# A change to a kernel

A Trainium2 kernel in raw Bass. Each change is traced through the code before it is run; then its result is given, and at the end why.

## The inputs

From the reference program:

~~~python
kernel_name = 'mk_conv_preact_d1_conv_nhwc128_6d1b78'
_drawn_inputs = setup_inputs
def setup_inputs(seed: int = 0):
    np.random.seed(seed)
    _w = jnp.asarray
    def _rec_inputs():
        import jax
        import jax.numpy as jnp
        _gk = jax.random.key(seed)
        x = -0.000125 + 0.9999 * jax.random.normal(jax.random.fold_in(_gk, 1), (16, 64, 256, 128), jnp.float32)
        return x
    x = _rec_inputs()
    def _L0_conv_setup():
        import jax, jax.numpy as jnp
        import numpy as np
        NUM_HEAD = 2
        key = jax.random.key(seed)
        k1, k2, k3 = jax.random.split(key, 3)
        B, G, L, C = (16, 64, 256, 128)
        x = jax.random.normal(k1, (B, G, L, C), dtype=jnp.float32)
        W_qkv = jax.random.normal(k2, (3 * C, C), dtype=jnp.float32) * C ** (-0.5)
        b_qkv = jax.random.normal(k3, (3 * C,), dtype=jnp.float32) * 0.02
        return {'x': x, 'W_qkv': W_qkv, 'b_qkv': b_qkv}
    _L0_conv_all = _L0_conv_setup()
    _L0_conv_in = {k: v for k, v in _L0_conv_all.items() if k in ('W_qkv', 'b_qkv', )}
    del _L0_conv_all
    return {
        "x": x,
        "L0_conv_W_qkv": _L0_conv_in["W_qkv"],
        "L0_conv_b_qkv": _L0_conv_in["b_qkv"],
    }
def setup_inputs(seed=0):
    import zlib
    import numpy as np
    out = dict(_drawn_inputs(seed))
    spreads = {}
    factors = {}
    for name, (base, spread) in spreads.items():
        noise = np.random.default_rng([zlib.crc32(name.encode()), seed]).standard_normal(out[name].shape)
        drawn = base * np.exp(spread * noise) if base else spread * noise
        out[name] = jnp.asarray(drawn.astype(out[name].dtype))
    for name, factor in factors.items():
        out[name] = (out[name] * factor).astype(out[name].dtype)
    return out
~~~

## The kernel

This version passes the check below. Lines that stand in the diff are not repeated here, as marked.

~~~python
import math
from contextlib import ExitStack
import concourse.bass as bass
from concourse import mybir
F32 = mybir.dt.float32
F32R = mybir.dt.float32r
F16 = mybir.dt.float16
I32 = mybir.dt.int32
ALU = mybir.AluOpType
ACT = mybir.ActivationFunctionType
AX = mybir.AxisListType
P = 128
UNROLL = 4
P_SCALE = 2.0 ** 15
V_TOP = 2.0 ** 14
EPS = 1e-5
def groupnorm_attention(nc: bass.Bass, x: bass.AP, w: bass.AP, b: bass.AP, out: bass.AP):
    IMAGES, ROWS, TOK, C = x.shape
    HEADS, GROUPS = 2, 32
    HC = C // HEADS
    GC = C // GROUPS
    J = TOK // P
    BLOCKS = IMAGES * ROWS
    LAST = BLOCKS - 1
    SCALE = 1.0 / math.sqrt(C)
# ... lines 26 to 42 stand in the diff
        def bank(name):
            return ctx.enter_context(nc.psum_tensor(name, [P, 512], F32))
        def sem(name):
# ... lines 46 to 78 stand in the diff
        st = sb("st", [P, 6, GROUPS])
        dev = sb("dev", [P, GROUPS, 2])
        wide = sb("wide", [P, 2, GROUPS, GC])
        norm = sb("norm", [P, 2, 2])
        mean_of = sb("mean_of", [P, P])
        var_of = sb("var_of", [P, P])
# ... lines 85 to 118 stand in the diff
        stat_mm = sem("stat_mm")
        w_loaded = sem("w_loaded")
# ... lines 121 to 150 stand in the diff
                sp.dma_start(b_in[:, t:t + 1], b[t * P:(t + 1) * P].rearrange("(d a) -> d a", a=1)).then_inc(w_loaded, 16)
# ... lines 152 to 300 stand in the diff
                if part == 0:
                    pe.wait_ge(stat_step, n + MEANS_READY)
                    pe.matmul(o_bank[:, STAT_AT:STAT_AT + GROUPS], mean_of[:, :], st[:, 0, :],
                              start=True, stop=True).then_inc(stat_mm, 1)
                elif part == 1:
                    pe.wait_ge(stat_step, n + SQUARES_READY)
                    pe.matmul(o_bank[:, STAT_AT:STAT_AT + GROUPS], var_of[:, :], st[:, 3, :], start=True, stop=True)
                    pe.transpose(o_bank[:, STAT_AT + GROUPS:STAT_AT + GROUPS + P],
                                 wide[:, 0, :, :].rearrange("p g c -> p (g c)"), ident[:, :]).then_inc(stat_mm, 1)
                else:
# ... lines 311 to 433 stand in the diff
                             ).then_inc(bn_done, 1)
            def measure_first(part, group):
                ins = dve.bn_stats(first_bn[:, group, 2 * part:2 * part + 2, :].rearrange("p a b -> p (a b)"),
                                   image[:, 0, part * LB:(part + 1) * LB, :].rearrange(
                                       "p r (j c) -> p (r j) c", j=J)[:, :, group * GC:(group + 1) * GC])
                if part == LOADS - 1:
                    ins.then_inc(bn_done, 1)
            def statistics(n, images, par, k, parts, bn, dev):
                if k > 1:
                    dve.wait_ge(stat_step, n + (k - 1))
                if k == 1:
                    dve.wait_ge(bn_done, (images + 1) * GROUPS)
                    ins = dve.tensor_reduce(st[:, 0, :], bn[:, :, :, 1], AX.X, ALU.add)
                elif k == 2:
                    dve.wait_ge(stat_mm, images * 3 + 1)
                    ins = dve.tensor_scalar(st[:, 1, :], o_bank[:, STAT_AT:STAT_AT + GROUPS], 2.0 / parts, None, ALU.mult)
                elif k == 3:
                    ins = dve.tensor_tensor(dev[:, :, :], bn[:, :, :, 1],
                                            st[:, 1, :].unsqueeze(2).broadcast_to([P, GROUPS, parts]), ALU.subtract)
                elif k == 4:
                    ins = dve.tensor_tensor(dev[:, :, :], dev[:, :, :], dev[:, :, :], ALU.mult)
                elif k == 5:
                    ins = dve.scalar_tensor_tensor(out=dev[:, :, :], in0=dev[:, :, :], scalar=HALF_COUNT * 2.0 / parts,
                                                   in1=bn[:, :, :, 2], op0=ALU.mult, op1=ALU.add)
                elif k == 6:
                    ins = dve.tensor_reduce(st[:, 3, :], dev[:, :, :], AX.X, ALU.add)
                elif k == 7:
                    ins = dve.tensor_scalar(wide[:, 0, :, :], st[:, 1, :].unsqueeze(2).broadcast_to([P, GROUPS, GC]),
                                            -1.0, None, ALU.mult)
                elif k == 8:
                    dve.wait_ge(stat_mm, images * 3 + 2)
                    ins = dve.tensor_scalar(st[:, 4, :], o_bank[:, STAT_AT:STAT_AT + GROUPS], EPS, None, ALU.add)
                elif k == 9:
                    ins = dve.tensor_copy(norm[:, par, 0:1], o_bank[:, STAT_AT + GROUPS:STAT_AT + GROUPS + 1])
                elif k == 10:
                    ins = dve.tensor_scalar(st[:, 2, :].bitcast(I32), st[:, 4, :].bitcast(I32), 1, None,
                                            ALU.logical_shift_right)
                elif k == 11:
                    ins = dve.tensor_scalar(st[:, 5, :].bitcast(I32), st[:, 2, :].bitcast(I32), -1.0,
                                            float(0x5F3759DF), ALU.mult, ALU.add)
                elif k in (12, 15, 18):
                    ins = dve.tensor_tensor(st[:, 2, :], st[:, 5, :], st[:, 5, :], ALU.mult)
                elif k in (13, 16, 19):
                    ins = dve.scalar_tensor_tensor(out=st[:, 2, :], in0=st[:, 2, :], scalar=-0.5,
                                                   in1=st[:, 4, :], op0=ALU.mult, op1=ALU.mult)
                elif k in (14, 17, 20):
                    ins = dve.scalar_tensor_tensor(out=st[:, 5, :], in0=st[:, 2, :], scalar=1.5,
                                                   in1=st[:, 5, :], op0=ALU.add, op1=ALU.mult)
                elif k == 21:
                    ins = dve.tensor_copy(wide[:, 1, :, :], st[:, 5, :].unsqueeze(2).broadcast_to([P, GROUPS, GC]))
# ... lines 484 to 497 stand in the diff
                n[0] += 1
# ... lines 499 to 527 stand in the diff
                    measure_first(part, group)
# ... lines 529 to 587 stand in the diff
            pool.wait_ge(const_done, 3)
            pool.affine_select(out=ident[:, :], in_=ident[:, :], compare_op=ALU.not_equal, fill=1.0, base=0,
                               pattern=[[-1, P]], channel_multiplier=1).then_inc(const_done, 1)
# ... lines 591 to 601 stand in the diff
    import numpy as _np
    import concourse.bacc as _bacc
    from concourse import mybir as _mybir
    from concourse.bass_utils import run_bass_kernel_spmd as _run
    nc = _bacc.Bacc("TRN2", target_bir_lowering=False, num_devices=1)
    arrays, args = {}, []
    for name in _INS:
        a = _np.ascontiguousarray(inputs[name])
        arrays[f"in_{name}_dram"] = a
        args.append(nc.dram_tensor(f"in_{name}_dram", a.shape, _mybir.dt.from_np(a.dtype), kind="ExternalInput").ap())
    shape = inputs["x"].shape
    args.append(nc.dram_tensor("out_0_dram", shape, _mybir.dt.float32, kind="ExternalOutput").ap())
    groupnorm_attention(nc, *args)
    r = _run(nc, [arrays], core_ids=[0])
    return r.results[0]["out_0_dram"]
~~~

## The check

Each version is built for the chip and then run in the instruction-level simulator with its race detector on. The run must end, and the outputs must be finite and agree with the reference within bounds. A version can fail by a data race, a semaphore race, a deadlock, NaN or inf, wrong values, a read of memory that it has not written, or a refusal by the build. The simulator fills memory that was never written with NaN and refuses most reads of bytes that still belong to an earlier tile.

## Change 1, to the kernel above

~~~diff
--- before.py
+++ after.py
@@ -26,17 +26,18 @@
     NORM_COUNT = ROWS * TOK * GC
     HALF_COUNT = ROWS * J * GC // 2
     assert C == P and J == 2 and ROWS * J * GC == 512 and BLOCKS % UNROLL == 0
-    PAIRS = ROWS // 2
     FINISH = 12
     STATS_FROM = ROWS - FINISH - GROUPS
     assert STATS_FROM % UNROLL == 0 and FINISH % UNROLL == 0
     X_AHEAD = 2
-    MEASURE = "measure"
+    MEASURE, LOAD = "measure", "load"
     LOADS = 4
-    assert LOADS * UNROLL <= STATS_FROM
     LB = ROWS // LOADS
+    SETTLE = UNROLL
+    assert SETTLE + LOADS * UNROLL <= STATS_FROM
+    QK, PAIR = HEADS * J * TOK, HEADS * J * J
     x_img = x.rearrange("n r (p j) c -> n p r (j c)", j=J)
-    out_pairs = out.rearrange("n (k r) (p j) c -> (n k) p r (j c)", r=2, j=J)
+    out_rows = out.rearrange("n r (p j) c -> (n r) p (j c)", j=J)
     with ExitStack() as ctx:
         def sb(name, shape, dt=F32):
             return ctx.enter_context(nc.sbuf_tensor(name, shape, dt))
@@ -46,33 +47,31 @@
             return ctx.enter_context(nc.semaphore(name))
         image = sb("image", [P, 2, ROWS, J * C])
         x_ring = sb("x_ring", [P, 4, J * C])
-        xb_ring = sb("xb_ring", [P, 4, J * C])
         y_ring = sb("y_ring", [P, 4, J * C])
-        xc_hi = sb("xc_hi", [P, 2, TOK], F32R)
-        xc_lo = sb("xc_lo", [P, 2, TOK], F32R)
-        qk_hi = sb("qk_hi", [P, 2, 2, TOK], F32R)
-        qk_lo = sb("qk_lo", [P, 2, 2, TOK], F32R)
-        prob = sb("prob", [P, 2, HEADS, J, TOK])
-        p_hi = sb("p_hi", [P, 2, HEADS, J * TOK], F16)
-        p_lo = sb("p_lo", [P, 2, HEADS, J * TOK], F16)
-        v_full = sb("v_full", [P, 2, J, HEADS, HC])
+        xc = sb("xc", [P, 4, TOK])
+        qk = sb("qk", [P, 2, 2, TOK])
+        prob = sb("prob", [P, 2, QK])
+        p_hi = sb("p_hi", [P, 2, QK], F16)
+        p_lo = sb("p_lo", [P, 2, QK], F16)
+        pt_hi = sb("pt_hi", [P, 4, PAIR, P], F16)
+        pt_lo = sb("pt_lo", [P, 4, PAIR, P], F16)
         v_hi = sb("v_hi", [P, 4, J, HEADS, HC + 1], F16)
         v_lo = sb("v_lo", [P, 4, J, HEADS, HC + 1], F16)
         neg_max = sb("neg_max", [P, 2, HEADS, J])
         rsum = sb("rsum", [P, 2, J * HEADS])
         o_norm = sb("o_norm", [P, 2, J * HEADS, HC])
-        o_back = sb("o_back", [P, 2, J * HEADS * HC])
         ident = sb("ident", [P, P])
         w_in = sb("w_in", [P, 3, C])
         b_in = sb("b_in", [P, 3])
         w_t = sb("w_t", [P, 3, C])
-        w_norm = sb("w_norm", [P, 3, C])
-        w_hi = sb("w_hi", [P, 2, 3, C], F32R)
-        w_lo = sb("w_lo", [P, 2, 3, C], F32R)
-        v_bound = sb("v_bound", [P, 4])
+        w_norm = sb("w_norm", [P, 2, 3, C])
+        bound = sb("bound", [P, 3])
+        v_scale = sb("v_scale", [P, 4])
         spread = sb("spread", [P, 2, P])
-        v_back = sb("v_back", [P, J, C])
-        v_bias = sb("v_bias", [P, J, C])
+        vb_row = sb("vb_row", [P, C])
+        vb_hi = sb("vb_hi", [P, C], F16)
+        vb_split = sb("vb_split", [P, C], F16)
+        half_ones = sb("half_ones", [P, P], F16)
         bn = sb("bn", [P, GROUPS, 2, 3])
         first_bn = sb("first_bn", [P, GROUPS, 2 * LOADS, 3])
         first_dev = sb("first_dev", [P, GROUPS, 2 * LOADS])
@@ -85,34 +84,30 @@
         xt_bank = bank("xt_bank")
         qk_bank = bank("qk_bank")
         v_bank = bank("v_bank")
-        s_bank = [bank(f"s_bank{h}") for h in range(HEADS)]
-        t_bank = [bank(f"t_bank{h}") for h in range(HEADS)]
+        s_bank = [[bank(f"s_bank{m}{h}") for h in range(HEADS)] for m in range(2)]
         o_bank = bank("o_bank")
         o_view = o_bank[:, 0:J * HEADS * (HC + 1)].rearrange("p (a c) -> p a c", c=HC + 1)
         first_in = [sem(f"first_in{i}") for i in range(LOADS)]
         loaded = [sem(f"loaded{i}") for i in range(2)]
         ring_in = [sem(f"ring_in{i}") for i in range(2)]
         stored = [sem(f"stored{i}") for i in range(2)]
+        hi_in = [sem(f"hi_in{i}") for i in range(2)]
+        lo_in = [sem(f"lo_in{i}") for i in range(2)]
         xt_done = sem("xt_done")
-        xhi_done = sem("xhi_done")
-        xlo_done = sem("xlo_done")
-        xb_done = sem("xb_done")
+        xc_done = sem("xc_done")
         qk_done = sem("qk_done")
-        qkhi_done = sem("qkhi_done")
-        qklo_done = sem("qklo_done")
+        qkc_done = sem("qkc_done")
         v_done = sem("v_done")
         vhi_done = sem("vhi_done")
         vlo_done = sem("vlo_done")
         s_done = sem("s_done")
         max_done = [sem(f"max_done{h}") for h in range(HEADS)]
-        exp_done = [sem(f"exp_done{h}") for h in range(HEADS)]
-        t_done = [sem(f"t_done{h}") for h in range(HEADS)]
-        phi_done = [sem(f"phi_done{h}") for h in range(HEADS)]
-        plo_done = [sem(f"plo_done{h}") for h in range(HEADS)]
+        exp_done = sem("exp_done")
+        phi_done = sem("phi_done")
+        plo_done = sem("plo_done")
         pv_done = sem("pv_done")
         rsum_done = sem("rsum_done")
         o_done = sem("o_done")
-        back_done = sem("back_done")
         y_done = sem("y_done")
         bn_done = sem("bn_done")
         stat_step = sem("stat_step")
@@ -121,30 +116,93 @@
         const_done = sem("const_done")
         setup_dve = sem("setup_dve")
         setup_pe = sem("setup_pe")
-        STAT_STEPS = 25
+        waited = sem("waited")
+        STAT_STEPS = 23
         MEANS_READY, SQUARES_READY, RSTD_READY = 1, 7, 21
         STAT_AT = J * HEADS * (HC + 1)
         STAT_MM_AT = (0, 2, 6)
         STAT_OPS_AT = {0: ((1,),), 1: ((2,), (3,), (4,), (5,)), 2: ((6,), (7,)), 3: ((8, 9), (10,), (11,), (12,)),
                        4: ((13,), (14,), (15,), (16,)), 5: ((17,), (18,), (19,), (20,)), 6: ((21,),),
-                       7: ((22,), (23,), (24,), (25,))}
+                       7: ((22,), (23,))}
         block = ctx.enter_context(nc.Block())
         def known_below(base, n):
             return isinstance(base, int) and base < n
+        def landed(base, v):
+            return base * 8 + 16 * (v // 2 + 1)
+        def wait_apart(eng, what, count):
+            eng.wait_ge(what, count).then_inc(waited, 1)
+        def schedule(eng, order, share=None):
+            def step(base, first_row, u, par, row=None, what=None):
+                def run(lead, stage, *head):
+                    v = u + lead
+                    if isinstance(base, int) and not 0 <= base + v <= LAST:
+                        return
+                    if row is None:
+                        at = (par, first_row + v)
+                    else:
+                        at = (par if 0 <= row + lead < ROWS else 1 - par, (row + lead) % ROWS)
+                    stage(*head, base, v, at)
+                def next_image(place):
+                    if what is not None and (place == MEASURE) == (what[0] == MEASURE):
+                        share(base, u, par, what, place)
+                order(run, next_image)
+            def run_image(img, par, first, last):
+                g = img * ROWS
+                start = SETTLE
+                if first:
+                    start = 2 * UNROLL
+                    for i in range(-2 * UNROLL, start):
+                        step(i // UNROLL * UNROLL, i // UNROLL * UNROLL, i % UNROLL, par, None,
+                             (LOAD, img + 1, 0) if i == UNROLL else None)
+                else:
+                    for i in range(SETTLE):
+                        step(g + i // UNROLL * UNROLL, 0, i % UNROLL, par, i)
+                with eng.Fori(0, (STATS_FROM - start) // UNROLL) as t:
+                    for u in range(UNROLL):
+                        step(t * UNROLL + g + start, t * UNROLL + start, u, par, None,
+                             (LOAD, img + 1, t + (start - SETTLE) // UNROLL) if u == 0 and not last else None)
+                with eng.Fori(0, GROUPS // UNROLL) as t:
+                    for u in range(UNROLL):
+                        step(t * UNROLL + g + STATS_FROM, t * UNROLL + STATS_FROM, u, par, None,
+                             None if last else (MEASURE, img + 1, t * UNROLL + u))
+                for i in range(FINISH):
+                    row = ROWS - FINISH + i
+                    step(g + row // UNROLL * UNROLL, 0, row % UNROLL, par, row,
+                         None if last else ("finish", img + 1, i))
+                if last:
+                    for i in range(2 * UNROLL):
+                        step(g + ROWS + i // UNROLL * UNROLL, 0, i % UNROLL, par, ROWS + i)
+            run_image(0, 0, True, False)
+            with eng.Fori(0, IMAGES // 2 - 1) as q:
+                for s in range(2):
+                    run_image(q * 2 + (1 + s), 1 - s, False, False)
+            run_image(IMAGES - 1, (IMAGES - 1) % 2, False, True)
         @block.sync
         def _(sp):
-            def load_image(img, part, parity):
-                rows = bass.ds(part * LB, LB)
-                sp.dma_start(image[:, parity, rows, :], x_img[img, :, rows, :]).then_inc(loaded[parity], 16)
-            def refill(g0, row0, parity, k):
-                if not known_below(g0, UNROLL):
-                    sp.wait_ge(xt_done, g0 + (2 * k + 2 - 4))
-                    sp.wait_ge(xb_done, g0 + (2 * k + 2 - 4))
-                sp.dma_start(x_ring[:, 2 * k:2 * k + 2, :],
-                             image[:, parity, bass.ds(row0 + 2 * k, 2), :]).then_inc(ring_in[k], 16)
-            def store(g0, pair0, k):
-                sp.wait_ge(y_done, g0 + (2 * k + 2))
-                sp.dma_start(out_pairs[bass.ds(pair0 + k, 1)].rearrange("a p r c -> (a p) r c"),
+            def refill(base, v, at):
+                par, row = at
+                if v % 2:
+                    return
+                k = v % 4 // 2
+                if known_below(base, 2 - v):
+                    sp.wait_ge(first_in[0], 16)
+                if not known_below(base, 4 - v):
+                    sp.wait_ge(xt_done, base + (v - 2))
+                sp.dma_start(x_ring[:, 2 * k:2 * k + 2, :], image[:, par, bass.ds(row, 2), :]).then_inc(ring_in[k], 16)
+            def transpose_high(base, v, at):
+                if not known_below(base, 4 - v):
+                    wait_apart(sp, pv_done, base + (v - 3))
+                wait_apart(sp, phi_done, base + (v + 1))
+                sp.dma_start_transpose(pt_hi[:, v % 4, :, :], p_hi[:, v % 2, :]).then_inc(hi_in[v % 2], 16)
+            def transpose_low(base, v, at):
+                wait_apart(sp, plo_done, base + (v + 1))
+                sp.dma_start_transpose(pt_lo[:, v % 4, :, :], p_lo[:, v % 2, :]).then_inc(lo_in[v % 2], 16)
+            def store(base, v, at):
+                if v % 2:
+                    return
+                k = v % 4 // 2
+                sp.wait_ge(y_done, base + (v + 2))
+                sp.dma_start(out_rows[bass.ds(base + v, 2)].rearrange("r p c -> p r c"),
                              y_ring[:, 2 * k:2 * k + 2, :]).then_inc(stored[k], 16)
             sp.dma_start(w_in[:, :, :], w.rearrange("(t d) c -> d t c", d=P)).then_inc(w_loaded, 16)
             for t in range(3):
@@ -152,149 +210,65 @@
             for part in range(LOADS):
                 sp.dma_start(image[:, 0, part * LB:(part + 1) * LB, :],
                              x_img[0, :, part * LB:(part + 1) * LB, :]).then_inc(first_in[part], 16)
-            def run_image(img, par, is_first, is_last):
-                g = img * ROWS
-                if is_first:
-                    sp.wait_ge(first_in[0], 16)
-                    assert 2 * UNROLL <= LB
-                    refill(0, 0, par, 0)
-                    refill(0, 0, par, 1)
-                def loop(t):
-                    for k in range(2):
-                        refill(t * UNROLL + g + UNROLL, t * UNROLL + UNROLL, par, k)
-                        if not known_below(t, 1) or not is_first:
-                            store(t * UNROLL + g - UNROLL, t * 2 + img * PAIRS - 2, k)
-                loop(0)
-                start = 1
-                if not is_last:
-                    if not is_first:
-                        for k in range(2):
-                            sp.wait_ge(ring_in[k], 4 * g)
-                    load_image(img + 1, 0, 1 - par)
-                    with sp.Fori(start, LOADS) as t:
-                        loop(t)
-                        load_image(img + 1, t, 1 - par)
-                    start = LOADS
-                with sp.Fori(0, ROWS // UNROLL - 1 - start) as t:
-                    loop(t + start)
-                for k in range(2):
-                    if not is_last:
-                        refill(g + ROWS, 0, 1 - par, k)
-                    store(g + (ROWS - 2 * UNROLL), img * PAIRS + (PAIRS - 4), k)
-                if is_last:
-                    for k in range(2):
-                        store(g + (ROWS - UNROLL), img * PAIRS + (PAIRS - 2), k)
-            run_image(0, 0, True, False)
-            with sp.Fori(0, IMAGES // 2 - 1) as q:
-                for s in range(2):
-                    run_image(q * 2 + (1 + s), 1 - s, False, False)
-            run_image(IMAGES - 1, (IMAGES - 1) % 2, False, True)
+            def order(run, next_image):
+                run(-2, transpose_low)
+                run(+5, refill)
+                run(-6, store)
+                run(-1, transpose_high)
+            schedule(sp, order)
             for k in range(2):
                 sp.wait_ge(stored[k], 16 * BLOCKS // 4)
-        def schedule(eng, order, share=None):
-            def step(base, u, par, row=None, what=None):
-                def run(lead, stage, *head):
-                    v = u + lead
-                    if isinstance(base, int) and not 0 <= base + v <= LAST:
-                        return
-                    stage(*head, base, v, par if row is None or 0 <= row + lead < ROWS else 1 - par)
-                def next_image(place):
-                    if what is not None and (place == MEASURE) == (what[0] == MEASURE):
-                        share(base, u, par, what, place)
-                order(run, next_image)
-            def run_image(img, par, first, last):
-                g = img * ROWS
-                start = 0
-                if first:
-                    start = 2 * UNROLL
-                    for i in range(-UNROLL, start):
-                        step(i // UNROLL * UNROLL, i % UNROLL, par)
-                with eng.Fori(0, (STATS_FROM - start) // UNROLL) as t:
-                    for u in range(UNROLL):
-                        step(t * UNROLL + g + start, u, par)
-                with eng.Fori(0, GROUPS // UNROLL) as t:
-                    for u in range(UNROLL):
-                        step(t * UNROLL + g + STATS_FROM, u, par, None,
-                             None if last else (MEASURE, img + 1, t * UNROLL + u))
-                for i in range(FINISH):
-                    row = ROWS - FINISH + i
-                    step(g + row // UNROLL * UNROLL, row % UNROLL, par, row, None if last else ("finish", img + 1, i))
-                if last:
-                    for u in range(UNROLL):
-                        step(g + ROWS, u, par)
-            run_image(0, 0, True, False)
-            with eng.Fori(0, IMAGES // 2 - 1) as q:
-                for s in range(2):
-                    run_image(q * 2 + (1 + s), 1 - s, False, False)
-            run_image(IMAGES - 1, (IMAGES - 1) % 2, False, True)
-        def split(base, v):
-            return base + v // UNROLL * UNROLL, v % UNROLL
         @block.tensor
         def _(pe):
-            def x_transpose(base, v, par):
-                g, m = split(base, v)
-                pe.wait_ge(ring_in[m // 2], 4 * g + 16)
+            def x_transpose(base, v, at):
+                m = v % 4
+                pe.wait_ge(ring_in[m // 2], base * 4 + 16 * (v // 4 + 1))
                 if not known_below(base, 1 - v):
-                    pe.wait_ge(xlo_done, base + v)
+                    pe.wait_ge(xc_done, base + v)
                 for j in range(J):
                     mm = pe.transpose(xt_bank[:, j * P:(j + 1) * P], x_ring[:, m, j * C:(j + 1) * C], ident[:, :])
                 mm.then_inc(xt_done, 1)
-            def project_qk(base, v, par):
-                pe.wait_ge(xlo_done, base + (v + 1))
+            def project_qk(base, v, at):
+                pe.wait_ge(xc_done, base + (v + 1))
                 if not known_below(base, 1 - v):
-                    pe.wait_ge(qklo_done, base + v)
-                m = v % 2
+                    pe.wait_ge(qkc_done, base + v)
                 for t in range(2):
-                    o = qk_bank[:, t * TOK:(t + 1) * TOK]
-                    pe.matmul(o, w_lo[:, par, t, :], xc_hi[:, m, :], start=True, stop=False)
-                    pe.matmul(o, w_hi[:, par, t, :], xc_lo[:, m, :], start=False, stop=False)
-                    mm = pe.matmul(o, w_hi[:, par, t, :], xc_hi[:, m, :], start=False, stop=True)
+                    mm = pe.matmul(qk_bank[:, t * TOK:(t + 1) * TOK], w_norm[:, at[0], t, :], xc[:, v % 4, :],
+                                   start=True, stop=True)
                 mm.then_inc(qk_done, 1)
-            def project_v(base, v, par):
+            def project_v(base, v, at):
                 if not known_below(base, 1 - v):
-                    pe.wait_ge(vhi_done, base + v)
-                m = v % 2
+                    pe.wait_ge(vlo_done, base + v)
+                pe.matmul(v_bank[:, 0:J * C], half_ones[:, :], vb_split[:, :].unsqueeze(1).broadcast_to([P, J, C]),
+                          start=True, stop=False)
                 for j in range(J):
-                    o = v_bank[:, j * C:(j + 1) * C]
-                    c = slice(j * P, (j + 1) * P)
-                    pe.matmul(o, xc_lo[:, m, c], w_hi[:, par, 2, :], start=True, stop=False)
-                    pe.matmul(o, xc_hi[:, m, c], w_lo[:, par, 2, :], start=False, stop=False)
-                    mm = pe.matmul(o, xc_hi[:, m, c], w_hi[:, par, 2, :], start=False, stop=True)
+                    mm = pe.matmul(v_bank[:, j * C:(j + 1) * C], xc[:, v % 4, j * P:(j + 1) * P],
+                                   w_norm[:, at[0], 2, :], start=False, stop=(j == J - 1))
                 mm.then_inc(v_done, 1)
-            def scores(base, v, par):
-                pe.wait_ge(qklo_done, base + (v + 1))
-                if not known_below(base, 1 - v):
-                    for h in range(HEADS):
-                        pe.wait_ge(exp_done[h], base + v)
+            def scores(base, v, at):
+                pe.wait_ge(qkc_done, base + (v + 1))
+                if not known_below(base, 2 - v):
+                    pe.wait_ge(exp_done, base + (v - 1))
                 m = v % 2
                 for a in range(J):
-                    for n, (q, k) in enumerate(((qk_lo, qk_hi), (qk_hi, qk_lo), (qk_hi, qk_hi))):
-                        for h in range(HEADS):
-                            c = slice(h * HC, (h + 1) * HC)
-                            mm = pe.matmul(s_bank[h][:, a * TOK:(a + 1) * TOK], q[c, m, 0, a * P:(a + 1) * P],
-                                           k[c, m, 1, :], start=(n == 0), stop=(n == 2))
+                    for h in range(HEADS):
+                        c = slice(h * HC, (h + 1) * HC)
+                        mm = pe.matmul(s_bank[m][h][:, a * TOK:(a + 1) * TOK], qk[c, m, 0, a * P:(a + 1) * P],
+                                       qk[c, m, 1, :], start=True, stop=True)
                 mm.then_inc(s_done, 1)
-            def p_transpose(h, base, v, par):
-                pe.wait_ge(exp_done[h], base + (v + 1))
-                if not known_below(base, 1 - v):
-                    pe.wait_ge(plo_done[h], base + v)
-                for j in range(J):
-                    for a in range(J):
-                        mm = pe.transpose(t_bank[h][:, j * TOK + a * P:j * TOK + (a + 1) * P],
-                                          prob[:, v % 2, h, a, j * P:(j + 1) * P], ident[:, :])
-                mm.then_inc(t_done[h], 1)
-            def values(base, v, par):
+            def values(base, v, at):
+                pe.wait_ge(hi_in[v % 2], landed(base, v))
+                pe.wait_ge(lo_in[v % 2], landed(base, v))
                 pe.wait_ge(vlo_done, base + (v + 1))
                 if not known_below(base, 1 - v):
                     pe.wait_ge(o_done, base + v)
-                m = v % 2
+                m = v % 4
                 for h in range(HEADS):
-                    pe.wait_ge(plo_done[h], base + (v + 1))
                     for a in range(J):
                         for j in range(J):
-                            c = slice(j * TOK + a * P, j * TOK + (a + 1) * P)
-                            for n, (pp, vv) in enumerate(((p_lo, v_hi), (p_hi, v_lo), (p_hi, v_hi))):
-                                mm = pe.matmul(o_view[:, a * HEADS + h, :], pp[:, m, h, c], vv[:, v % 4, j, h, :],
+                            i = (h * J + a) * J + j
+                            for n, (pp, vv) in enumerate(((pt_lo, v_hi), (pt_hi, v_lo), (pt_hi, v_hi))):
+                                mm = pe.matmul(o_view[:, a * HEADS + h, :], pp[:, m, i, :], vv[:, m, j, h, :],
                                                start=(j == 0 and n == 0), stop=(j == J - 1 and n == 2))
                 mm.then_inc(pv_done, 1)
             def statistics(n, part):
@@ -311,123 +285,112 @@
                     pe.wait_ge(stat_step, n + RSTD_READY)
                     pe.transpose(o_bank[:, STAT_AT:STAT_AT + P],
                                  wide[:, 1, :, :].rearrange("p g c -> p (g c)"), ident[:, :]).then_inc(stat_mm, 1)
-            pe.wait_ge(const_done, 12)
-            pe.wait_ge(setup_dve, 9)
+            pe.wait_ge(const_done, 13)
+            pe.wait_ge(setup_dve, 5)
             for t in range(3):
-                pe.transpose(s_bank[0][:, t * P:(t + 1) * P], w_in[:, t, :], ident[:, :])
+                pe.transpose(s_bank[0][0][:, t * P:(t + 1) * P], w_in[:, t, :], ident[:, :])
             for i in range(2):
-                mm = pe.transpose(s_bank[1][:, i * P:(i + 1) * P], spread[:, i, :], ident[:, :])
+                mm = pe.transpose(s_bank[0][1][:, i * P:(i + 1) * P], spread[:, i, :], ident[:, :])
             mm.then_inc(setup_pe, 1)
             for part in range(3):
                 statistics(0, part)
             pe.wait_ge(stat_step, STAT_STEPS)
-            def share(base, u, par, what, pos):
-                if what[2] in STAT_MM_AT:
-                    pe.wait_ge(o_done, base + (u - 2))
+            def share(base, u, par, what, place):
+                if what[0] == "finish" and what[2] in STAT_MM_AT:
+                    pe.wait_ge(o_done, base + (u - 3))
                     statistics(what[1] * STAT_STEPS, STAT_MM_AT.index(what[2]))
             def order(run, next_image):
+                run(0, scores)
                 run(+1, project_qk)
-                run(-1, p_transpose, 0)
-                run(0, scores)
-                run(-1, p_transpose, 1)
-                run(+1, project_v)
+                run(0, project_v)
                 next_image(0)
-                run(-2, values)
+                run(-3, values)
                 run(+3, x_transpose)
             schedule(pe, order, share)
         @block.scalar
         def _(act):
-            def x_high(base, v, par):
-                m = v % 2
+            def x_copy(base, v, at):
                 act.wait_ge(xt_done, base + (v + 1))
-                if not known_below(base, 2 - v):
-                    act.wait_ge(v_done, base + (v - 1))
-                act.activation(xc_hi[:, m, :], xt_bank[:, 0:TOK], ACT.Identity,
-                               bias=norm[:, par, 0:1]).then_inc(xhi_done, 1)
-            def qk_high(base, v, par):
-                m = v % 2
+                if not known_below(base, 4 - v):
+                    act.wait_ge(v_done, base + (v - 3))
+                act.activation(xc[:, v % 4, :], xt_bank[:, 0:TOK], ACT.Identity,
+                               bias=norm[:, at[0], 0:1]).then_inc(xc_done, 1)
+            def qk_copy(base, v, at):
                 act.wait_ge(qk_done, base + (v + 1))
                 if not known_below(base, 2 - v):
                     act.wait_ge(s_done, base + (v - 1))
                 for t in range(2):
-                    ins = act.activation(qk_hi[:, m, t, :], qk_bank[:, t * TOK:(t + 1) * TOK], ACT.Identity,
+                    ins = act.activation(qk[:, v % 2, t, :], qk_bank[:, t * TOK:(t + 1) * TOK], ACT.Identity,
                                          bias=b_in[:, t:t + 1])
-                ins.then_inc(qkhi_done, 1)
-            def v_high(base, v, par):
+                ins.then_inc(qkc_done, 1)
+            def v_high(base, v, at):
                 act.wait_ge(v_done, base + (v + 1))
                 if not known_below(base, 4 - v):
                     act.wait_ge(pv_done, base + (v - 3))
-                bank_view = v_bank[:, 0:J * C].rearrange("p (j h c) -> p j h c", j=J, h=HEADS)
-                if not known_below(base, 2 - v):
-                    act.wait_ge(vlo_done, base + (v - 1))
-                act.activation(v_full[:, v % 2, :, :, :], bank_view, ACT.Copy)
-                act.activation(v_hi[:, v % 4, :, :, 0:HC], bank_view, ACT.Copy).then_inc(vhi_done, 1)
-            def exponent(h, base, v, par):
+                act.activation(v_hi[:, v % 4, :, :, 0:HC],
+                               v_bank[:, 0:J * C].rearrange("p (j h c) -> p j h c", j=J, h=HEADS),
+                               ACT.Copy).then_inc(vhi_done, 1)
+            def exponent(h, base, v, at):
                 m = v % 2
                 act.wait_ge(max_done[h], base + (v + 1))
-                if not known_below(base, 2 - v):
-                    act.wait_ge(t_done[h], base + (v - 1))
+                if h == 0 and not known_below(base, 2 - v):
+                    act.wait_ge(plo_done, base + (v - 1))
                 for a in range(J):
-                    ins = act.activation(prob[:, m, h, a, :], s_bank[h][:, a * TOK:(a + 1) * TOK], ACT.Exp,
+                    c = (h * J + a) * TOK
+                    ins = act.activation(prob[:, m, c:c + TOK], s_bank[m][h][:, a * TOK:(a + 1) * TOK], ACT.Exp,
                                          bias=neg_max[:, m, h, a:a + 1])
-                ins.then_inc(exp_done[h], 1)
-            def p_high(h, base, v, par):
-                act.wait_ge(t_done[h], base + (v + 1))
-                if not known_below(base, 2 - v):
-                    act.wait_ge(pv_done, base + (v - 1))
-                act.activation(p_hi[:, v % 2, h, :], t_bank[h][:, :], ACT.Copy,
-                               scale=P_SCALE).then_inc(phi_done[h], 1)
-            act.wait_ge(setup_dve, 13)
-            def share(base, u, par, what, pos):
-                if what[2] == FINISH - X_AHEAD:
+                if h == HEADS - 1:
+                    ins.then_inc(exp_done, 1)
+            act.wait_ge(setup_dve, 16)
+            def share(base, u, par, what, place):
+                if what[0] == LOAD:
+                    part = what[2]
+                    if not isinstance(what[1], int) or what[1] > 1:
+                        act.wait_ge(y_done, (what[1] - 1) * ROWS)
+                    rows = bass.ds(part * LB, LB)
+                    act.dma_start(image[:, 1 - par, rows, :], x_img[what[1], :, rows, :]).then_inc(loaded[1 - par], 16)
+                elif what[0] == "finish" and what[2] == FINISH - X_AHEAD:
                     act.wait_ge(stat_step, (what[1] + 1) * STAT_STEPS)
             def order(run, next_image):
                 next_image(0)
-                run(+2, x_high)
-                run(+1, qk_high)
+                run(-1, exponent, 0)
+                run(-1, exponent, 1)
+                run(+2, x_copy)
+                run(+1, qk_copy)
                 run(0, v_high)
-                run(-1, p_high, 0)
-                run(-1, p_high, 1)
-                run(0, exponent, 0)
-                run(0, exponent, 1)
             schedule(act, order, share)
         @block.vector
         def _(dve):
-            def x_low(base, v, par):
-                m = v % 2
-                dve.wait_ge(xhi_done, base + (v + 1))
-                dve.scalar_tensor_tensor(out=xc_lo[:, m, :], in0=xt_bank[:, 0:TOK], scalar=norm[:, par, 0:1],
-                                         in1=xc_hi[:, m, :].bitcast(F32), op0=ALU.add,
-                                         op1=ALU.subtract).then_inc(xlo_done, 1)
-            def qk_low(base, v, par):
-                m = v % 2
-                dve.wait_ge(qkhi_done, base + (v + 1))
-                for t in range(2):
-                    ins = dve.scalar_tensor_tensor(out=qk_lo[:, m, t, :], in0=qk_bank[:, t * TOK:(t + 1) * TOK],
-                                                   scalar=b_in[:, t:t + 1], in1=qk_hi[:, m, t, :].bitcast(F32),
-                                                   op0=ALU.add, op1=ALU.subtract)
-                ins.then_inc(qklo_done, 1)
-            def row_max(h, base, v, par):
+            def row_max(h, base, v, at):
                 m = v % 2
                 dve.wait_ge(s_done, base + (v + 1))
-                dve.tensor_reduce(neg_max[:, m, h, :], s_bank[h][:, :].rearrange("p (a k) -> p a k", a=J),
+                if not known_below(base, 2 - v):
+                    dve.wait_ge(exp_done, base + (v - 1))
+                dve.tensor_reduce(neg_max[:, m, h, :], s_bank[m][h][:, :].rearrange("p (a k) -> p a k", a=J),
                                   AX.X, ALU.max, negate=True).then_inc(max_done[h], 1)
-            def p_low(h, base, v, par):
-                dve.wait_ge(phi_done[h], base + (v + 1))
-                dve.scalar_tensor_tensor(out=p_lo[:, v % 2, h, :], in0=t_bank[h][:, :], scalar=P_SCALE,
-                                         in1=p_hi[:, v % 2, h, :], op0=ALU.mult,
-                                         op1=ALU.subtract).then_inc(plo_done[h], 1)
-            def sums(base, v, par):
+            def p_low(base, v, at):
+                dve.wait_ge(phi_done, base + (v + 1))
+                if not known_below(base, 2 - v):
+                    dve.wait_ge(lo_in[v % 2], landed(base, v - 2))
+                dve.scalar_tensor_tensor(out=p_lo[:, v % 2, :], in0=prob[:, v % 2, :], scalar=P_SCALE,
+                                         in1=p_hi[:, v % 2, :], op0=ALU.mult,
+                                         op1=ALU.subtract).then_inc(plo_done, 1)
+            def v_low(base, v, at):
+                dve.wait_ge(vhi_done, base + (v + 1))
+                dve.tensor_tensor(v_lo[:, v % 4, :, :, 0:HC],
+                                  v_bank[:, 0:J * C].rearrange("p (j h c) -> p j h c", j=J, h=HEADS),
+                                  v_hi[:, v % 4, :, :, 0:HC], ALU.subtract).then_inc(vlo_done, 1)
+            def sums(base, v, at):
                 dve.wait_ge(pv_done, base + (v + 1))
                 dve.reciprocal(rsum[:, v % 2, :], o_view[:, :, HC]).then_inc(rsum_done, 1)
-            def divide(base, v, par):
+            def divide(base, v, at):
                 m = v % 2
                 dve.wait_ge(rsum_done, base + (v + 1))
                 if not known_below(base, 2 - v):
-                    dve.wait_ge(back_done, base + (v - 1))
-                dve.tensor_tensor(o_norm[:, m, :, :], o_view[:, :, 0:HC],
-                                  rsum[:, m, :].unsqueeze(2).broadcast_to([P, J * HEADS, HC]),
-                                  ALU.mult).then_inc(o_done, 1)
+                    dve.wait_ge(y_done, base + (v - 1))
+                dve.scalar_tensor_tensor(out=o_norm[:, m, :, :], in0=o_view[:, :, 0:HC], scalar=v_scale[:, 2:3],
+                                         in1=rsum[:, m, :].unsqueeze(2).broadcast_to([P, J * HEADS, HC]),
+                                         op0=ALU.mult, op1=ALU.mult).then_inc(o_done, 1)
             def measure(group, par):
                 dve.bn_stats(bn[:, bass.ds(group, 1), :, :].rearrange("p g a b -> p (g a b)"),
                              image[:, par, :, :].rearrange("p r (j c) -> p (r j) c", j=J)[:, :, bass.ds(group * GC, GC)]
@@ -484,14 +447,9 @@
                 elif k == 22:
                     dve.wait_ge(stat_mm, images * 3 + 3)
                     ins = dve.tensor_copy(norm[:, par, 1:2], o_bank[:, STAT_AT:STAT_AT + 1])
-                elif k == 23:
-                    ins = dve.tensor_scalar(w_norm[:, :, :], w_t[:, :, :], norm[:, par, 1:2], None, ALU.mult)
-                elif k == 24:
-                    ins = dve.tensor_copy(w_hi[:, par, :, :], w_norm[:, :, :])
                 else:
                     assert k == STAT_STEPS
-                    ins = dve.tensor_tensor(w_lo[:, par, :, :], w_norm[:, :, :], w_hi[:, par, :, :].bitcast(F32),
-                                            ALU.subtract)
+                    ins = dve.tensor_scalar(w_norm[:, par, :, :], w_t[:, :, :], norm[:, par, 1:2], None, ALU.mult)
                 ins.then_inc(stat_step, 1)
             n = [0]
             def chain(ins):
@@ -499,29 +457,29 @@
                 ins.then_inc(setup_dve, 1)
                 dve.wait_ge(setup_dve, n[0])
             dve.wait_ge(w_loaded, 64)
-            dve.tensor_reduce(v_bound[:, 0:1], w_in[:, 2, :], AX.X, ALU.add, apply_absolute_value=True)\
-                .then_inc(setup_dve, 1)
-            n[0] += 1
             chain(dve.tensor_scalar(w_in[:, 0, :], w_in[:, 0, :], SCALE, None, ALU.mult))
-            chain(dve.tensor_scalar(v_bound[:, 1:2], v_bound[:, 0:1], math.sqrt(NORM_COUNT), 2.0 ** -60,
-                                    ALU.mult, ALU.max))
-            chain(dve.tensor_scalar(v_bound[:, 2:3].bitcast(I32), v_bound[:, 1:2].bitcast(I32), 0x7F800000, None,
-                                    ALU.bitwise_and))
-            chain(dve.tensor_scalar(v_bound[:, 2:3], v_bound[:, 2:3], 1.0 / V_TOP, None, ALU.mult))
-            chain(dve.reciprocal(v_bound[:, 3:4], v_bound[:, 2:3]))
-            chain(dve.tensor_scalar(w_in[:, 2, :], w_in[:, 2, :], v_bound[:, 3:4], None, ALU.mult))
+            dve.tensor_reduce(bound[:, 0:1], w_in[:, 2, :], AX.X, ALU.add, apply_absolute_value=True)
+            chain(dve.tensor_reduce(bound[:, 1:2], b_in[:, 2:3], AX.X, ALU.add, apply_absolute_value=True))
+            chain(dve.tensor_scalar(bound[:, 2:3], bound[:, 0:1], math.sqrt(NORM_COUNT), bound[:, 1:2],
+                                    ALU.mult, ALU.add))
             dve.wait_ge(const_done, 4)
-            chain(dve.tensor_scalar(spread[:, 0, :], mean_of[:, :], 0.0, v_bound[:, 2:3], ALU.mult, ALU.add))
+            chain(dve.tensor_scalar(spread[:, 0, :], mean_of[:, :], 0.0, bound[:, 2:3], ALU.mult, ALU.add))
             chain(dve.tensor_scalar(spread[:, 1, :], mean_of[:, :], 0.0, b_in[:, 2:3], ALU.mult, ALU.add))
             dve.wait_ge(setup_pe, 1)
-            chain(dve.tensor_copy(w_t[:, :, :], s_bank[0][:, 0:3 * P].rearrange("p (t c) -> p t c", t=3)))
-            for j in range(J):
-                chain(dve.tensor_copy(v_back[:, j, :], s_bank[1][:, 0:P]))
-            dve.tensor_scalar(b_in[:, 0:1], b_in[:, 0:1], SCALE, None, ALU.mult).then_inc(setup_dve, 1)
-            n[0] += 1
-            for j in range(J):
-                chain(dve.tensor_copy(v_bias[:, j, :], s_bank[1][:, P:2 * P]))
-            assert n[0] == 15
+            chain(dve.tensor_reduce(v_scale[:, 0:1], s_bank[0][1][:, 0:P], AX.X, ALU.max))
+            chain(dve.tensor_scalar(v_scale[:, 0:1], v_scale[:, 0:1], 2.0 ** -60, None, ALU.max))
+            chain(dve.tensor_scalar(v_scale[:, 1:2].bitcast(I32), v_scale[:, 0:1].bitcast(I32), 0x7F800000, None,
+                                    ALU.bitwise_and))
+            chain(dve.tensor_scalar(v_scale[:, 2:3], v_scale[:, 1:2], 1.0 / V_TOP, None, ALU.mult))
+            chain(dve.reciprocal(v_scale[:, 3:4], v_scale[:, 2:3]))
+            chain(dve.tensor_copy(w_t[:, 0:2, :], s_bank[0][0][:, 0:2 * P].rearrange("p (t c) -> p t c", t=2)))
+            chain(dve.tensor_scalar(w_t[:, 2, :], s_bank[0][0][:, 2 * P:3 * P], v_scale[:, 3:4], None, ALU.mult))
+            chain(dve.tensor_scalar(vb_row[:, :], s_bank[0][1][:, P:2 * P], v_scale[:, 3:4], None, ALU.mult))
+            chain(dve.tensor_copy(vb_hi[:, :], vb_row[:, :]))
+            chain(dve.tensor_tensor(vb_split[:, :], vb_row[:, :], vb_hi[:, :], ALU.subtract))
+            chain(dve.tensor_scalar(b_in[:, 0:1], b_in[:, 0:1], SCALE, None, ALU.mult))
+            chain(dve.tensor_copy(vb_split[0:P // 2, :], vb_hi[0:P // 2, :]))
+            assert n[0] == 17
             for part in range(LOADS):
                 dve.wait_ge(first_in[part], 16)
                 for group in range(GROUPS):
@@ -529,59 +487,49 @@
             for k in range(1, STAT_STEPS + 1):
                 statistics(0, 0, 0, k, 2 * LOADS, first_bn, first_dev)
             dve.wait_ge(stat_step, STAT_STEPS)
-            def share(base, u, par, what, pos):
+            def share(base, u, par, what, place):
                 if what[0] == MEASURE:
                     if u == 0:
                         dve.wait_ge(loaded[1 - par], (what[1] - 1 + par) * (8 * LOADS)
                                     + (1 - par) * (16 * LOADS))
                     measure(what[2], 1 - par)
-                else:
+                elif what[0] == "finish":
                     ops = STAT_OPS_AT.get(what[2], ())
-                    if pos < len(ops):
-                        for k in ops[pos]:
+                    if place < len(ops):
+                        for k in ops[place]:
                             statistics(what[1] * STAT_STEPS, what[1], 1 - par, k, 2, bn, dev)
-                    elif pos == 0 and what[2] == FINISH - X_AHEAD:
+                    elif place == 0 and what[2] == FINISH - X_AHEAD:
                         dve.wait_ge(stat_step, (what[1] + 1) * STAT_STEPS)
             def order(run, next_image):
+                run(-4, sums)
                 next_image(0)
-                run(-2, p_low, 1)
+                run(-2, p_low)
                 next_image(1)
-                run(+2, x_low)
-                run(-3, divide)
-                run(+1, qk_low)
                 next_image(2)
+                run(-4, divide)
+                run(-1, v_low)
                 run(0, row_max, 0)
                 run(0, row_max, 1)
                 next_image(3)
-                run(-1, p_low, 0)
                 next_image(MEASURE)
-                run(-2, sums)
             schedule(dve, order, share)
         @block.gpsimd
         def _(pool):
-            def v_low(base, v, par):
-                m = v % 2
-                pool.wait_ge(vhi_done, base + (v + 1))
-                pool.tensor_tensor(v_lo[:, v % 4, :, :, 0:HC], v_full[:, m, :, :, :], v_hi[:, v % 4, :, :, 0:HC],
-                                   ALU.subtract).then_inc(vlo_done, 1)
-            def add_bias(base, v, par):
-                g, m = split(base, v)
-                pool.wait_ge(ring_in[m // 2], 4 * g + 16)
+            def p_high(base, v, at):
+                if not known_below(base, 2 - v):
+                    wait_apart(pool, hi_in[v % 2], landed(base, v - 2))
+                    wait_apart(pool, plo_done, base + (v - 1))
+                wait_apart(pool, exp_done, base + (v + 1))
+                pool.tensor_scalar(p_hi[:, v % 2, :], prob[:, v % 2, :], P_SCALE, 1.0, ALU.mult,
+                                   ALU.mult).then_inc(phi_done, 1)
+            def finish(base, v, at):
+                par, row = at
+                m = v % 4
+                pool.wait_ge(o_done, base + (v + 1))
                 if not known_below(base, 4 - v):
-                    pool.wait_ge(y_done, base + (v - 3))
-                pool.tensor_tensor(xb_ring[:, m, :], x_ring[:, m, :],
-                                   v_bias[:, :, :].rearrange("p j c -> p (j c)"), ALU.add).then_inc(xb_done, 1)
-            def finish(base, v, par):
-                g, m = split(base, v)
-                pool.wait_ge(o_done, base + (v + 1))
-                pool.tensor_tensor(o_back[:, v % 2, :], o_norm[:, v % 2, :, :].rearrange("p a c -> p (a c)"),
-                                   v_back[:, :, :].rearrange("p j c -> p (j c)"), ALU.mult).then_inc(back_done, 1)
-                pool.wait_ge(back_done, base + (v + 1))
-                pool.wait_ge(xb_done, base + (v + 1))
-                if not known_below(base, 4 - v):
-                    pool.wait_ge(stored[m // 2], 4 * g)
-                pool.tensor_tensor(y_ring[:, m, :], xb_ring[:, m, :], o_back[:, v % 2, :],
-                                   ALU.add).then_inc(y_done, 1)
+                    pool.wait_ge(stored[m // 2], base * 4 + 16 * (v // 4))
+                pool.tensor_tensor(y_ring[:, m, :], image[:, par, bass.ds(row, 1), :].rearrange("p a c -> p (a c)"),
+                                   o_norm[:, v % 2, :, :].rearrange("p a c -> p (a c)"), ALU.add).then_inc(y_done, 1)
             pool.memset(ident[:, :], 0.0).then_inc(const_done, 1)
             pool.memset(mean_of[:, :], 1.0 / (2 * P)).then_inc(const_done, 1)
             pool.memset(var_of[:, :], 1.0 / NORM_COUNT).then_inc(const_done, 1)
@@ -591,11 +539,10 @@
             for m in range(4):
                 pool.memset(v_hi[:, m, :, :, HC:HC + 1], 1.0).then_inc(const_done, 1)
                 pool.memset(v_lo[:, m, :, :, HC:HC + 1], 0.0).then_inc(const_done, 1)
-            pool.wait_ge(setup_dve, 15)
+            pool.memset(half_ones[:, :], 2.0 / P).then_inc(const_done, 1)
             def order(run, next_image):
-                run(-2, v_low)
-                run(0, add_bias)
-                run(-3, finish)
+                run(-4, finish)
+                run(-1, p_high)
             schedule(pool, order)
 _INS = ["x", "L0_conv_W_qkv", "L0_conv_b_qkv"]
 def kernel(**inputs):
~~~

### Trace

1. Hunks in order.
- Constants: `SETTLE=4`, `LB=16`, `QK=1024`, `PAIR=8`, `STATS_FROM=20`, `out_rows`.
- SBUF: f32 `xc`, `qk`, `w_norm[2]`; new `pt_hi/pt_lo` (4 slots, F16), `v_scale`, `vb_*`, `half_ones`.
- PSUM: `s_bank[2][2]` replaces `t_bank`; still 8 banks.
- Semaphores: `hi_in`, `lo_in`, `xc_done`, `qkc_done`, `waited`; single `exp_done/phi_done/plo_done`.
- `schedule` shared by all engines, with `at=(par,row)`, LOAD steps, `STAT_STEPS=23`.
- SP: refill, two DMA transposes, store. Image loads move to ACT.
- PE: f32 matmuls, an F16 bias matmul into `v_bank`. ACT, DVE, Pool stages and leads are rewritten, as is the setup.

2. Do all engines cover the same steps? Image 0: -8..7 static, Fori (20-8)/4=3 trips for 8..19, then 20..51 and 52..63. Later images: 0..3, Fori 4 trips for 4..19. The last image adds 8 drain steps; leads run from -6 to +5, so all are covered. Loads for image 1: part 0 at i=4, then `t+(8-4)//4` = 1,2,3. Later images load parts 0..3. That gives 64 per image on `loaded`, equal to the DVE wait: image 1 needs 0+64, image 2 needs 2*32=64, image 3 needs 64+64=128.

3. DMA counts. `landed(base,v)=base*8+16*(v//2+1)`: block B is the (B//2+1)-th on its parity. base=4, v=-3 (B=1): 32+16*(-1)=16, correct. `ring_in`: base*4+16*(v//4+1); B=5 from base 4, v=1 gives 32, the second refill of k=0 (B=4), correct. `stored` in finish, B=4: 16, store of blocks 0,1. Final wait 16*1024/4=4096 matches 256 stores per k.

4. Can two DMAs share a semaphore in flight? transpose_high(B+2) waits `phi_done>=B+3`; p_high(B+2) first waited `hi_in>=landed(B)`. The low side is the same through p_low's `lo_in` wait. Refill(B) waits `xt_done>=B-2`, so transposes of B-4 and B-3, which waited on the previous refill. Store(B+4) waits y_done, whose finish waited `stored`. For `hi_in`, `lo_in`, `ring_in` and `stored`, the second increment always follows the wait on the first. Both transposes come from SP, one stream, so the Trainium skill page "DMA: Bandwidth & Descriptors" on two transposing streams does not apply; the dtype is 2-byte as it requires.

5. Setup counts. `const_done`: 3+1+8+1=13, matching PE. DVE chain numbers: scale 1, reduce pair 2, bound 3, spread 4 and 5 (PE waits 5), v_scale 6..10, w_t 11,12, vb_row 13, vb_hi 14, vb_split 15, b_in 16 (ACT waits 16), copy 17. The unsignalled reduce writes `bound[:,0:1]`, read only after the wait on the next DVE instruction. PE stages start after `stat_step>=23`, which DVE raises after all 17, so `vb_split` is written. The first scores write to `s_bank[0][*]` also follows those setup reads.

6. SBUF reuse.
- `xc` slot B%4: x_copy waits `v_done>=B-3`; project_qk(B-4) runs a step before project_v(B-4) on PE and matmuls complete in order.
- project_v(B) has no `xc_done` wait; project_qk(B) waited B+1 a step earlier on PE.
- `prob`: exponent h=0 waits `plo_done>=B-1`; p_low(B-2) waited phi_done, so both readers are done; h=1 follows on ACT.
- `p_hi`: p_high waits `hi_in` and `plo_done>=B-1`. 
- `pt_lo` slot B%4: transpose_low(B) at step B+2 has no `pv_done` wait, but transpose_high(B) at step B+1 on SP waited `pv_done>=B-3`.
- `v_lo`: v_low waits vhi_done, behind v_high's `pv_done>=B-3`.
- `rsum` slot B%2: sums(B) waits pv_done; values(B) waited `o_done>=B`, covering divide(B-2).
- `neg_max`: `exp_done>=B-1` in row_max.
- `image[1-par]` load: ACT waits `y_done>=(img)*64`, all finishes of the previous image; refills from it completed upstream of those finishes. Refill at row 59 with lead +5 reads row 0 of the next image: it waits `xt_done>=B-2`; that PE transpose (lead +3, step row 58) follows statistics part 2 at i=6 (row 58), downstream of DVE's `loaded` wait. Closed. Image 0 rows 16+ rely on `xt_done`, behind `stat_step`, behind all `first_in`.

7. PSUM. `v_bank`: ACT read, then DVE read after vhi_done, then PE after `vlo_done>=B`. `s_bank[m][h]`: row_max, then exponent after max_done, then scores(B+2) after `exp_done>=B+1`. Head 1 uses partitions 64..127 with its own bank.
`o_bank` statistics: at PE step s the share waits `o_done>=s-3`, meaning divide(s-4) done, then writes STAT_AT, then values(s-3). DVE at step s+1 opens with sums(s-3), waiting pv_done, so PE is past the bank; ops k=2, 8, 9, 22 at place 0 of i=1,3,7 come next, before divide(s-3), and values(s-2) waits that divide. Part 1 at i=2 waits `stat_step>=7`: ops 6,7 at DVE i=2 places 0,1, before divide(s-4); no cycle. Part 2 at i=6 needs op 21 at DVE place 0, after sums(s-4), whose values ran at PE step s-1. Closed.

8. Accumulation in `v_bank`. The first matmul (start) writes columns 0:256 of the bank; j=0 and j=1 add with start=False onto set bits, per the Trainium skill page "PSUM — Partial Sum Buffer". Sum over partitions: (2/128)*(64*hi+64*lo)=hi+lo, the scaled bias. The moving operand is a stride-0 broadcast of F16, 256 columns; the Trainium skill does not say whether the build accepts it.

9. Deadlock by step. SP step s: low(s-2) needs DVE step s p_low, which needs phi(s-2) from Pool step s-1 and lo_in(s-4); DVE's earlier sums(s-4) needs values at PE s-1, needing low(s-4), SP step s-2. Refill(s+5) needs x_transpose(s+2), PE s-1. high(s-1) needs p_high at Pool s, after finish(s-4), needing DVE s divide and stored(s-8), issued at SP step s-2. p_high(s-1) needs exp at ACT s, needing row_max at DVE s-1. PE s project_qk(s+1) needs x_copy at ACT s-1. ACT s x_copy(s+2) needs PE s-1. The ACT load wait at row 4 needs finish(g-1) at Pool step g+3. No wait points to a later step cyclically.

10. Norm parity. x_copy with lead +2 at i=10 uses the next parity after the `stat_step` wait at place 0. PE project_qk follows through xc_done. In Fori steps `at[0]=par`; rows 4..51 with these leads stay inside the image where parity matters (finish at row 4-4=0).

11. Values. The transpose of `[128,1024]` into `[128,8,128]` is assumed to give block i=(h*J+a)*J+j, matching prob column (h*J+a)*256+j*128; key order agrees with `v` from `xc[:, j*P:]`. p_hi ≤ 2^15 fits F16. v is bounded by 2^15 after the global scale; divide multiplies `v_scale[:,2]` back, and softmax weights sum to one so the bias carries through. `divide` has one PSUM input and 3-dim operands.

12. Space per partition: image 131072; rings and xc, qk 16384; prob 8192; p_hi/lo 8192; pt 16384; v 2080; o_norm 2048; w 6144; rest about 9 KiB. About 195 KiB, below 208.

13. No certain fault follows. Remaining risks, in order: build acceptance of the 3-D `dma_start_transpose`, the broadcast moving operand, `wait_ge(...).then_inc`; then the detector on many-engine `waited` increments, which nothing waits on. The riskiest new access is the `pt_lo` write, closed by `wait_apart(sp, pv_done, base + (v - 3))` in transpose_high. The forecast is a pass.

Verdict before the run: it passes the check (chance of passing: 66 in 100).

### Result

The version passed the check. It also gave the right result on a Trainium2 chip.

## Why change 1 passed

A near version failed with a data race:

~~~text
PsumBankConflict: PSUM bank conflict (core 0): DVE READ(o_bank) and the earlier PE WRITE(o_bank) both use PSUM bank 7, partitions 0-31, and nothing orders them: the earlier instruction is PE instruction #1799 and engine DVE is only synchronized with PE instructions through #1775.
Prior Instruction I-2215 :  PE Matmult out=[dt.float32@o_bank_set+195:[[512, 128], [1, 65]]] in=[dt.float16@v_hi_set+455:[[1040, 128], [1, 65]], dt.float16@pt_hi_set+1920:[[4096, 128], [1, 128]]] start_tensor_calc=False stop_tensor_calc=True tile_size=(128, 128) tile_position=(0, 0)  update:S[pv_done]++1
[cut]
~~~

From that version to this one:

~~~diff
--- before.py
+++ after.py
@@ -502,11 +502,11 @@
                         dve.wait_ge(stat_step, (what[1] + 1) * STAT_STEPS)
             def order(run, next_image):
+                run(-4, sums)
                 next_image(0)
-                run(-4, sums)
                 run(-2, p_low)
                 next_image(1)
+                next_image(2)
                 run(-4, divide)
                 run(-1, v_low)
-                next_image(2)
                 run(0, row_max, 0)
                 run(0, row_max, 1)
~~~

The near version broke at `o_bank`. It holds both `o_view` and the statistics columns from `STAT_AT`. The Trainium skill page "PSUM — Partial Sum Buffer" states that two engines on one bank and quadrant collide even at disjoint columns, and the message applies the same rule.

PE issues `statistics` at `next_image(0)` and then `run(-3, values)`. The DVE reads at place 0 (k = 2, 8, 9, 22) wait for PE at most through `stat_mm`, which does not cover the `values` matmuls that follow. `run(-4, sums)` now stands first in the DVE step: its `dve.wait_ge(pv_done, base + (v + 1))` covers that `values`. The next `values` waits on `o_done` from `divide`, which comes after these reads.

The near version ran `next_image(0)` before `sums`. Its message names a PE write that updates `pv_done`. #1799 − #1775 = 24, the matmul count of one `values` (2·2·2·3). `pt_hi_set+1920` = 1024 + 7·128 is slot 1, which fits block 49 at PE step 52, so the read is likely k = 2; the reading instruction is cut.

In the kernel before the change, `next_image(0)` also came first. There `run(-2, sums)` closed the previous step and covered `run(-2, values)`. Place 2 holds no `o_bank` read, so moving `next_image(2)` does not bear on this conflict.

The trace in hindsight. The forecast was right. Step 7 decided it: it placed `sums` and its `pv_done` wait ahead of the statistics reads of `o_bank`, the order the near version lacked. Step 13 named the `pt_lo` write as riskiest instead.

Step 12 is false. "v 2080" counts one tensor; `v_hi` and `v_lo` take 4160 bytes. "rest about 9 KiB" is 10872 bytes, and "About 195 KiB" is 203448 bytes, about 199 KiB, still below 208.

Step 11 rested on a guessed block order for `dma_start_transpose`; the right result on the chip settles it. The pass also settles the build doubts of steps 8 and 13 (broadcast moving operand, 3-D transpose, `wait_apart`) and the detector doubt on `waited`.

To carry over. When stage leads or the order within a step change and one PSUM bank holds two results, check each read of that bank against every PE write issued after the one it waits for. The covering wait may belong to a neighbouring stage on the reading engine, so its position in the step matters.
